# A change to a kernel

A Trainium2 kernel in raw Bass. Each change is traced through the code before it is run; then its result is given, and at the end why.

## The inputs

From the reference program:

~~~python
kernel_name = 'mk_prb_d2_jaxref_r8_0b889a'
~~~

The reference program's inputs, by name, type and shape:

~~~text
L0_attn_x: float32 [4, 512, 256]
L0_attn_Wz: float32 [256, 256]
L0_attn_bz: float32 [256]
L0_attn_Wn: float32 [256, 256]
L0_attn_bn: float32 [256]
L0_ffn_router_w: float32 [8, 256]
L0_ffn_gate_w: float32 [8, 256, 176]
L0_ffn_up_w: float32 [8, 256, 176]
L0_ffn_down_w: float32 [8, 176, 256]
L0_ffn_s_gate_w: float32 [256, 352]
L0_ffn_s_gate_b: float32 [352]
L0_ffn_s_up_w: float32 [256, 352]
L0_ffn_s_up_b: float32 [352]
L0_ffn_s_down_w: float32 [352, 256]
L0_ffn_s_down_b: float32 [256]
L1_attn_W_DKV_w: float32 [64, 256]
L1_attn_W_DKV_b: float32 [64]
L1_attn_W_UK_w: float32 [2048, 64]
L1_attn_W_UK_b: float32 [2048]
L1_attn_W_UV_w: float32 [2048, 64]
L1_attn_W_UV_b: float32 [2048]
L1_attn_W_KR_w: float32 [64, 128]
L1_attn_W_KR_b: float32 [64]
L1_attn_W_DQ_w: float32 [192, 256]
L1_attn_W_DQ_b: float32 [192]
L1_attn_W_UQ_w: float32 [2048, 192]
L1_attn_W_UQ_b: float32 [2048]
L1_attn_W_QR_w: float32 [64, 128]
L1_attn_W_QR_b: float32 [64]
L1_attn_W_O_w: float32 [256, 2048]
L1_attn_W_O_b: float32 [256]
L1_ffn_w_router: float32 [8, 256]
L1_ffn_wg: float32 [8, 640, 256]
L1_ffn_wu: float32 [8, 640, 256]
L1_ffn_wd: float32 [8, 256, 640]
L1_ffn_sg: float32 [2, 640, 256]
L1_ffn_su: float32 [2, 640, 256]
L1_ffn_sd: float32 [2, 256, 640]
~~~

## The kernel

This version passes the check below. Parts that the changes do not touch are left out, as marked.

~~~python
from contextlib import ExitStack
import concourse.bass as bass
from concourse import mybir
F32 = mybir.dt.float32
F32R = mybir.dt.float32r
I32 = mybir.dt.int32
U32 = mybir.dt.uint32
ALU = mybir.AluOpType
ACT = mybir.ActivationFunctionType
AX = mybir.AxisListType
P = 128
BATCH, SEQ, DIM = 4, 512, 256
TOKENS = BATCH * SEQ
NT = TOKENS // P
TPC = SEQ // P
KD = DIM // P
E = 8
# ... lines 18 to 36 left out
    def sb(self, name, shape, dt=F32):
        t = self.stack.enter_context(self.nc.sbuf_tensor(name, shape, dt))
        return t
# ... lines 40 to 107 left out
def norm_route_tensor(pe, G, n, ps):
# ... lines 109 to 132 left out
    pe.matmul(ps[:, 6, 0:P], G.ones[:, :], flat, start=True, stop=True).then_inc(n.rank_done, 1)
    pe.wait_ge(n.ranks_read, 1)
def norm_route_scalar(act, G, n, ps, softmax):
    act.wait_ge(n.varp_ready, 1)
    act.activation(n.std[:, :], n.varp[:, :], ACT.Sqrt).then_inc(n.std_ready, 1)
    for g in range(PAIRS):
        act.wait_ge(n.tr_done, g + 1)
        act.activation(G.xT_hi[:, :, g * 256:(g + 1) * 256],
                       ps[:, g % 4, :].rearrange("p (k c) -> p k c", k=KD), ACT.Copy).then_inc(n.hi_done, 1)
    for i in range(BATCH):
        act.wait_ge(n.logitsT_done, i + 1)
        act.activation(n.logitsT[:, i * SEQ:(i + 1) * SEQ], ps[0:E, 4 + i, :], ACT.Copy).then_inc(n.logitsT_up, 1)
# ... lines 145 to 150 left out
def norm_route_vector(dve, G, n, ps, x, x_landed, softmax):
# ... lines 152 to 155 left out
    dve.tensor_tensor(n.rw_lo[:, :, :], n.rw[:, :, :], n.rw_hi[:, :, :], ALU.subtract).then_inc(n.rw_split, 1)
# ... lines 157 to 172 left out
    for t in range(NT):
        dve.tensor_scalar(n.xn[:, t, :], x[:, t, :], n.mv[:, t, 0:1], n.rstd[:, t:t + 1],
                          ALU.subtract, ALU.mult).then_inc(n.xn_ready, 1)
    for g in range(PAIRS):
        dve.wait_ge(n.tr_done, g + 1)
        dve.wait_ge(n.hi_done, g + 1)
        dve.tensor_tensor(G.xT_lo[:, :, g * 256:(g + 1) * 256], ps[:, g % 4, :].rearrange("p (k c) -> p k c", k=KD),
                          G.xT_hi[:, :, g * 256:(g + 1) * 256], ALU.subtract).then_inc(n.lo_done, 1)
    wide = [P, NT, E]
    def each(a):
        return a.unsqueeze(2).to_broadcast(wide)
    if softmax:
# ... lines 185 to 187 left out
        dve.tensor_tensor(n.probs[:, :, :], lg, each(n.rmax[:, :]), ALU.subtract).then_inc(n.rmax_ready, 1)
# ... lines 189 to 243 left out
def scatter_gpsimd(pool, G, n, sorted_x):
    for r in range(TOPK):
        pool.wait_ge(n.slots_ready, r + 1)
        for t in range(NT):
            pool.wait_ge(n.xn_ready, t + 1)
            pool.indirect_dma_start(sorted_x[:, :], bass.IndirectOffsetOnAxis(ap=G.slot[:, r, t:t + 1], axis=0),
                                    n.xn[:, t, :], None).then_inc(n.scattered, 16)
class Routed:
    def __init__(self, c, L, hidden, rows, banks):
        self.L, self.I, self.rows, self.n = L, hidden, rows, hidden // rows
# ... lines 254 to 261 left out
        self.hT = c.sb(f"hT{L}", [rows, 2, self.n * P])
# ... lines 263 to 285 left out
def rsync(sp, R, sorted_x, sorted_y, first):
    def load(i, k):
# ... lines 288 to 291 left out
        sp.dma_start(R.xg[:, k % 2, :], sorted_x[bass.ds(row, P), :]).then_inc(R.x_in[k % 2], 16)
    def store(i, k):
# ... lines 294 to 296 left out
        sp.dma_start(sorted_y[bass.ds(row, P), :], R.y[:, k % 2, :]).then_inc(R.y_stored[k % 2], 16)
# ... lines 298 to 310 left out
def rtensor(pe, G, R, W, ps, eid_ready, weights_landed):
    wide, down0 = 2 * R.I, KD * 2 * R.I
    def x_transposes(i, k):
# ... lines 314 to 316 left out
        for d in range(KD):
            last = pe.transpose(ps[:, 4, d * P:(d + 1) * P], R.xg[:, k % 2, d * P:(d + 1) * P], G.ident[:, :])
        last.then_inc(R.x_tr, 1)
    def expert(i, k):
        t = 2 * i + k
        return pe.value_load(G.eid[0:1, bass.ds(t, 1)], min_val=0, max_val=E - 1)
    def gate_up(i, k):
        e = expert(i, k)
        at = pe.snap(e * R.stride)
# ... lines 326 to 329 left out
        for b in range(R.banks):
            for d in range(KD):
                last = pe.matmul(ps[:, R.gates[k % 2] + b, 0:R.width], R.xT[:, k % 2, d * P:(d + 1) * P],
                                 W[:, bass.ds(at + (d * wide + b * R.width), R.width)],
                                 start=(d == 0), stop=(d == KD - 1))
        last.then_inc(R.gu_done, 1)
    def h_transposes(i, k):
# ... lines 337 to 339 left out
        for c in range(R.n):
            last = pe.transpose(ps[0:R.rows, 5 + c // 4, (c % 4) * P:(c % 4) * P + P],
                                R.h[:, c * R.rows:(c + 1) * R.rows], G.ident[:, :])
        last.then_inc(R.h_tr, 1)
    def down(i, k):
        e = expert(i, k)
        at = pe.snap(e * R.stride)
# ... lines 347 to 349 left out
        for c in range(R.n):
            last = pe.matmul(ps[:, 7, 0:DIM], R.hT[:, k % 2, c * P:(c + 1) * P],
                             W[0:R.rows, bass.ds(at + (down0 + c * DIM), DIM)], start=(c == 0), stop=(c == R.n - 1))
# ... lines 353 to 371 left out
def rscalar(act, R, ps):
    gw = R.banks // 2 if R.banks > 1 else 1
    def x_up(i, k):
        act.wait_ge(R.x_tr, 2 * i + (k + 1))
        act.activation(R.xT[:, k % 2, :], ps[:, 4, 0:DIM], ACT.Copy).then_inc(R.x_up, 1)
# ... lines 377 to 382 left out
    def y_up(i, k):
# ... lines 384 to 386 left out
        act.activation(R.y[:, k % 2, :], ps[:, 7, 0:DIM], ACT.Copy).then_inc(R.y_up, 1)
# ... lines 388 to 401 left out
def rvector(dve, R, ps):
    gw = R.banks // 2 if R.banks > 1 else 1
    def h(i, k):
# ... lines 405 to 409 left out
        dve.tensor_tensor(dst, up, s, ALU.mult).then_inc(R.h_done, 1)
    def h_up(i, k):
        dve.wait_ge(R.h_tr, 2 * i + (k + 1))
        n = min(R.n, 4)
        if R.n > 4:
            dve.tensor_copy(R.hT[:, k % 2, 4 * P:R.n * P], ps[0:R.rows, 6, 0:(R.n - 4) * P])
        dve.tensor_copy(R.hT[:, k % 2, 0:n * P], ps[0:R.rows, 5, 0:n * P]).then_inc(R.h_up, 1)
# ... lines 417 to 422 left out
def gather_gpsimd(pool, G, R, sorted_y, first, second, gathered):
    for u in range(2):
        pool.wait_ge(R.y_stored[u], 16 * ((MAX_TILES + 1 - u) // 2))
    for t in range(NT):
        for r, dst in enumerate((first, second)):
            pool.indirect_dma_start(dst[:, t, :], None, sorted_y[:, :],
                                    bass.IndirectOffsetOnAxis(ap=G.slot[:, r, t:t + 1], axis=0)
                                    ).then_inc(gathered[t // TPC], 16)
def combine_vector(dve, G, acc, first, second, gathered, summed, added, g):
    dve.wait_ge(gathered[g], 16 * TOPK * TPC)
    dve.wait_ge(added, g + 2)
    for t in range(g * TPC, (g + 1) * TPC):
        dve.scalar_tensor_tensor(out=acc[:, t, :], in0=first[:, t, :], scalar=G.weight[:, 0, t:t + 1],
                                 in1=acc[:, t, :], op0=ALU.mult, op1=ALU.add).then_inc(summed, 1)
        dve.wait_ge(summed, 2 * t + 1)
        dve.scalar_tensor_tensor(out=acc[:, t, :], in0=second[:, t, :], scalar=G.weight[:, 1, t:t + 1],
                                 in1=acc[:, t, :], op0=ALU.mult, op1=ALU.add).then_inc(summed, 1)
class LoopChain:
    def __init__(self, engine, sem, i, per):
        self.engine, self.sem, self.i, self.per, self.k = engine, sem, i, per, 0
# ... lines 443 to 448 left out
def split_gpsimd(pool, raw, hi, lo, landed, steps, count):
# ... lines 450 to 453 left out
    pool.tensor_tensor(lo, raw, hi, ALU.subtract).then_inc(steps, 1)
    return count + 2
def make_constants(nc, c, G):
    G.ident = c.sb("ident", [P, P])
    G.tri = c.sb("tri", [P, P])
    G.upper = c.sb("upper", [P, P], F32R)
    G.ones = c.sb("ones", [P, P], F32R)
    G.fones = c.sb("fones", [P, NT])
    G.zeros = c.sb("zeros", [P, DIM])
    G.eiota_i = c.sb("eiota_i", [P, NT, E], I32)
    G.eiota = c.sb("eiota", [P, NT, E])
    G.mult_i = c.sb("mult_i", [P, NT], I32)
    G.mult128 = c.sb("mult128", [P, NT])
    G.tiota_i = c.sb("tiota_i", [1, MAX_TILES], I32)
    G.tiota = c.sb("tiota", [1, MAX_TILES])
    G.weight = c.sb("weight", [P, TOPK, NT])
    G.slot = c.sb("slot", [P, TOPK, NT], U32)
    G.eid = c.sb("eid", [1, MAX_TILES], I32)
    filled, made = c.sem("filled"), c.sem("made")
    with nc.Block() as block:
        @block.gpsimd
        def _(pool):
            pool.memset(G.ident[:, :], 0.0).then_inc(filled, 1)
            pool.memset(G.tri[:, :], 1.0).then_inc(filled, 1)
            pool.memset(G.ones[:, :].bitcast(F32), 1.0).then_inc(filled, 1)
# ... lines 479 to 484 left out
            pool.affine_select(out=G.ident[:, :], in_=G.ident[:, :], compare_op=ALU.not_equal, fill=1.0, base=0,
# ... lines 486 to 494 left out
def layer0(nc, G, ps, A, sorted_x, sorted_y, x_dram):
    with ExitStack() as stack:
        c = Ctx(nc, stack)
        hidden = c.sb("hidden", [P, (KD + len(S0)) * SEQ])
        h, hf = (hidden[:, a * SEQ:b * SEQ].rearrange("p (k c) -> p k c", k=b - a)
# ... lines 500 to 509 left out
        z, keep, s = (raw[:, i * KD * SEQ:(i + 1) * KD * SEQ].rearrange("p (k c) -> p k c", k=KD) for i in range(3))
# ... lines 511 to 514 left out
        sb = c.sb("sgu_b", [P, 2 * len(S0)])
        db, db_hi, db_lo = (c.sb(f"db_{s}", [1, DIM], d) for s, d in (("w", F32), ("hi", F32R), ("lo", F32R)))
        hs_hi, hs_lo = (c.sb(f"sh_{s}", [P, len(S0), SEQ], F32R) for s in ("hi", "lo"))
        x_landed = [c.sem(f"x_landed{i}") for i in range(BATCH)]
        (gw_in, gb_in, su_in, sd_in, sb_in, db_in, experts_in, zeroed, wsplit, gru_free, gru_mm, gates_done, gru_chain,
         gru_h, gate_done, up_done, silu_done, hf_done, hhi_done, hs_split, htr_done, down_done, bias_ready, summed) = (
            c.sem(f"{s}_0") for s in ("gw_in", "gb_in", "su_in", "sd_in", "sb_in", "db_in", "experts_in", "zeroed", "wsplit",
                              "gru_free", "gru_mm", "gates_done", "gru_chain", "gru_h", "gate_done", "up_done",
                              "silu_done", "hf_done", "hhi_done", "hs_split", "htr_done", "down_done", "bias_ready",
                              "summed"))
        gathered = [c.sem(f"gathered0_{g}") for g in range(BATCH)]
# ... lines 526 to 530 left out
        with nc.Block() as block:
            @block.sync
            def _(sp):
                for i in range(BATCH):
                    sp.dma_start(x[:, i * TPC:(i + 1) * TPC, :],
                                 x_dram[i * SEQ:(i + 1) * SEQ, :].rearrange("(t p) d -> p t d", p=P)
# ... lines 537 to 544 left out
                sp.dma_start(sorted_x.rearrange("(p a) d -> p a d", p=P),
                             G.zeros[:, :].unsqueeze(1).to_broadcast([P, MAX_TILES, DIM])).then_inc(zeroed, 16)
# ... lines 547 to 549 left out
            def _(pool):
# ... lines 551 to 556 left out
                gather_gpsimd(pool, G, R, sorted_y, first, second, gathered)
            @block.tensor
            def _(pe):
                norm_route_tensor(pe, G, n, ps)
                pe.wait_ge(wsplit, 8)
                def sequence(i):
                    pe.wait_ge(gru_free, i + 1)
                    for m in range(4):
                        for k in range(KD):
                            w2 = [w[:, k, m * P:(m + 1) * P] for w in (gw_hi, gw_lo)]
                            x2 = [a[:, k, bass.ds(SEQ * i, SEQ)] for a in (G.xT_hi, G.xT_lo)]
# ... lines 568 to 571 left out
                    for ci, rows in enumerate(S0):
                        if ci == 2:
                            pe.wait_ge(hf_done, 3 * i + 1)
                        for part, bank, done in ((0, GATE[ci], gate_done), (SI0, UP[ci], up_done)):
                            for k in range(KD):
                                w2 = [w[:, k, part + ci * P:part + ci * P + rows] for w in (su_hi, su_lo)]
                                x2 = [a[:, k, bass.ds(SEQ * i, SEQ)] for a in (G.xT_hi, G.xT_lo)]
                                for q, (a, b) in enumerate(split_passes(w2, x2)):
                                    last = pe.matmul(ps[0:rows, bank, :], a, b, start=(k == 0 and q == 0),
                                                     stop=(k == KD - 1 and q == 2))
                            last.then_inc(done, 1)
                    pe.wait_ge(gru_h, 2 * i + 2)
                    pe.wait_ge(hf_done, 3 * i + 2)
                    for j in range(TPC):
                        for e in range(KD):
                            last = pe.transpose(ps[:, 4 + j // 2, (j % 2) * DIM + e * P:(j % 2) * DIM + (e + 1) * P],
                                                h[:, e, j * P:(j + 1) * P], G.ident[:, :])
                    last.then_inc(htr_done, 1)
                    pe.wait_ge(hs_split, 3 * i + 3)
                    for j in range(TPC):
                        out = ps[:, j // 2, (j % 2) * DIM:(j % 2 + 1) * DIM]
                        pe.matmul(out, G.ones[0:1, :], db_hi[:, :], start=True, stop=False)
                        pe.matmul(out, G.ones[0:1, :], db_lo[:, :], start=False, stop=False)
                        for ci, rows in enumerate(S0):
                            h2 = [a[0:rows, ci, j * P:(j + 1) * P] for a in (hs_hi, hs_lo)]
                            w2 = [w[0:rows, ci, :] for w in (sd_hi, sd_lo)]
# ... lines 598 to 609 left out
            def _(act):
# ... lines 611 to 613 left out
                def sequence(i):
                    for e in range(KD):
                        act.wait_ge(gru_mm, 4 * i + (e + 1))
                        act.activation(z[:, e, :], ps[:, e, :], ACT.Sigmoid, bias=gb[:, e:e + 1]
                                       ).then_inc(gates_done, 1)
                        act.activation(keep[:, e, :], ps[:, e, :], ACT.Sigmoid, bias=gbn[:, e:e + 1], scale=-1.0
                                       ).then_inc(gates_done, 1)
                    for e in range(KD):
                        act.wait_ge(gru_mm, 4 * i + (e + 3))
                        act.activation(s[:, e, :], ps[:, KD + e, :], ACT.Sigmoid, bias=gb[:, KD + e:KD + e + 1]
                                       ).then_inc(gates_done, 1)
                    def silu(ci):
                        rows = S0[ci]
                        act.wait_ge(gate_done, 3 * i + (ci + 1))
                        act.activation(hf[0:rows, ci, :], ps[0:rows, GATE[ci], :], ACT.Silu,
                                       bias=sb[0:rows, ci:ci + 1]).then_inc(silu_done, 1)
                    def round_h(ci):
                        rows = S0[ci]
                        act.wait_ge(hf_done, 3 * i + (ci + 1))
                        act.activation(hs_hi[0:rows, ci, :], hf[0:rows, ci, :], ACT.Copy).then_inc(hhi_done, 1)
# ... lines 634 to 645 left out
            def _(dve):
# ... lines 647 to 650 left out
                dve.tensor_scalar(gbn[:, :], gb[:, 0:2], -1.0, None, ALU.mult).then_inc(bias_ready, 1)
                dve.tensor_scalar(gb05[:, :], gb[:, 2:4], 0.5, None, ALU.add).then_inc(bias_ready, 1)
                dve.wait_ge(bias_ready, 2)
                def sequence(i):
                    link = LoopChain(dve, gru_chain, i, 5)
                    def gru(e):
# ... lines 657 to 659 left out
                        link(dve.tensor_tensor(z[:, e, :], z[:, e, :], s[:, e, :], ALU.mult))
                        dve.tensor_tensor_scan(h[:, e, :], keep[:, e, :], z[:, e, :], 0.5, ALU.mult,
                                               ALU.add).then_inc(gru_h, 1)
                    def shared(ci):
                        rows = S0[ci]
                        dve.wait_ge(up_done, 3 * i + (ci + 1))
                        dve.wait_ge(silu_done, 3 * i + (ci + 1))
                        dve.scalar_tensor_tensor(out=hf[0:rows, ci, :], in0=ps[0:rows, UP[ci], :],
                                                 scalar=sb[0:rows, 3 + ci:4 + ci], in1=hf[0:rows, ci, :],
                                                 op0=ALU.add, op1=ALU.mult).then_inc(hf_done, 1)
                    def rest(ci):
                        rows = S0[ci]
                        dve.wait_ge(hhi_done, 3 * i + (ci + 1))
                        dve.tensor_tensor(hs_lo[0:rows, ci, :], hf[0:rows, ci, :], hs_hi[0:rows, ci, :],
                                          ALU.subtract).then_inc(hs_split, 1)
# ... lines 675 to 683 left out
                    link(dve.tensor_tensor(acc_flat[:, bass.ds(CHUNK * i, CHUNK)], ps_flat[:, 4 * 512:6 * 512],
                                           x_flat[:, bass.ds(CHUNK * i, CHUNK)], ALU.add))
                    dve.wait_ge(down_done, i + 1)
                    dve.tensor_tensor(acc_flat[:, bass.ds(CHUNK * i, CHUNK)], ps_flat[:, 0:2 * 512],
                                      acc_flat[:, bass.ds(CHUNK * i, CHUNK)], ALU.add).then_inc(gru_free, 1)
# ... lines 689 to 693 left out
                combine_vector(dve, G, G.acc, first, second, gathered, summed, gru_free, 0)
                sequence(EARLY + 1)
                for g in range(1, BATCH):
                    combine_vector(dve, G, G.acc, first, second, gathered, summed, gru_free, g)
def layer1_shared(nc, G, ps, A, sorted_x):
    with ExitStack() as stack:
        c = Ctx(nc, stack)
        n = NormRoute(c, 1)
        NC = I1 // C1
        wide, down0, stride = 2 * I1, KD * 2 * I1, KD * 2 * I1 + NC * DIM
        raw = c.sb("s1_raw", [P, stride])
        w_hi, w_lo = c.sb("s1_hi", [P, stride], F32R), c.sb("s1_lo", [P, stride], F32R)
        hf = c.sb("s1_h", [P, 2, SEQ])
        hs_hi, hs_lo = c.sb("s1_hs_hi", [P, NC, SEQ], F32R), c.sb("s1_hs_lo", [P, NC, SEQ], F32R)
# ... lines 708 to 711 left out
        half = stride // 2
        with nc.Block() as block:
# ... lines 714 to 736 left out
            def _(pe):
                norm_route_tensor(pe, G, n, ps)
                for j in range(NSH):
                    pe.wait_ge(wsplit, 2 + 2 * j)
                    with pe.Fori(j * BATCH, (j + 1) * BATCH) as i:
                        for ci in range(NC):
                            pe.wait_ge(hf_done, NC * i + (ci + 1))
                            for part, bank, done in ((0, 2 * (ci % 2), gate_done), (I1, 2 * (ci % 2) + 1, up_done)):
                                for k in range(KD):
                                    at = k * wide + part + ci * P
                                    w2 = [w[:, at:at + P] for w in (w_hi, w_lo)]
                                    x2 = [a[:, k, bass.ds(SEQ * i - SEQ * BATCH * j, SEQ)]
# ... lines 749 to 752 left out
                                last.then_inc(done, 1)
# ... lines 754 to 759 left out
            def _(act):
                norm_route_scalar(act, G, n, ps, False)
                for j in range(NSH):
                    if j > 0:
                        act.wait_ge(down_done, j * BATCH)
                        act.wait_ge(raw_in, 16 * (j + 1))
                        act.activation(w_hi[:, 0:half], raw[:, 0:half], ACT.Copy).then_inc(round_done, 1)
                        act.activation(w_hi[:, half:stride], raw[:, half:stride], ACT.Copy).then_inc(round_done, 1)
                    with act.Fori(j * BATCH, (j + 1) * BATCH) as i:
# ... lines 769 to 773 left out
                        def round_h(ci):
                            act.wait_ge(hf_done, NC * i + (ci + 3))
                            act.activation(hs_hi[:, ci, :], hf[:, ci % 2, :], ACT.Copy).then_inc(hhi_done, 1)
# ... lines 777 to 783 left out
            def _(dve):
# ... lines 785 to 787 left out
                for j in range(NSH):
                    if j > 0:
                        dve.wait_ge(round_done, 1)
                        dve.tensor_tensor(w_lo[:, 0:half], raw[:, 0:half], w_hi[:, 0:half], ALU.subtract
                                          ).then_inc(wsplit, 1)
                        dve.wait_ge(round_done, 2)
                        dve.tensor_tensor(w_lo[:, half:stride], raw[:, half:stride], w_hi[:, half:stride],
                                          ALU.subtract).then_inc(wsplit, 1)
                    with dve.Fori(j * BATCH, (j + 1) * BATCH) as i:
                        def product(ci):
                            dve.wait_ge(up_done, NC * i + (ci + 1))
                            dve.wait_ge(silu_done, NC * i + (ci + 1))
                            dve.tensor_tensor(hf[:, ci % 2, :], ps[:, 2 * (ci % 2) + 1, :], hf[:, ci % 2, :], ALU.mult
                                              ).then_inc(hf_done, 1)
                        def rest(ci):
                            dve.wait_ge(hhi_done, NC * i + (ci + 1))
                            dve.tensor_tensor(hs_lo[:, ci, :], hf[:, ci % 2, :], hs_hi[:, ci, :], ALU.subtract
# ... lines 805 to 811 left out
                        tiles = G.acc[:, bass.ds(TPC * i - TPC * BATCH * j, TPC), :]
# ... lines 813 to 838 left out
HEADS, HD = 16, 128
QC, KVC = 192, 64
QR = [96, 97]
HP = HEADS // 2
HALF = 2
SCALE = float(HD) ** -0.5
def attention(nc, G, ps, A, sorted_y, out_dram, stored):
    with ExitStack() as stack:
        c = Ctx(nc, stack)
        N_hi, N_lo = (c.sb(f"N_{s}", [QR[1], 2, HEADS * KVC], F32R) for s in ("hi", "lo"))
        U_hi, U_lo = (c.sb(f"U_{s}", [QR[1], 2, HEADS], F32R) for s in ("hi", "lo"))
        M = c.sb("M", [P, HP, DIM])
# ... lines 851 to 853 left out
        dk_hi, dk_lo = (c.sb(f"dk_{s}", [P, KD, 2 * KVC], F32R) for s in ("hi", "lo"))
        dq_b, dk_b = c.sb("dq_b", [QR[0], 2]), c.sb("dk_b", [P, 1])
        with ExitStack() as first:
            f = Ctx(nc, first)
            uq = f.sb("uq", [P, HEADS, QC + 1])
            uk = f.sb("uk", [P, HEADS, KVC + 1])
            uv = f.sb("uv", [P, HEADS, KVC])
            wo = f.sb("wo", [P, HEADS, DIM])
            uv_b, o_b = f.sb("uv_b", [P, HEADS]), f.sb("o_b", [1, DIM])
            dq, dk = f.sb("dq", [P, KD, QC]), f.sb("dk", [P, KD, 2 * KVC])
# ... lines 864 to 866 left out
        ckv = [c.sb(f"ckv_{s}", [P, TOKENS], F32R) for s in ("hi", "lo")]
        vall = c.sb("vall", [P, 2, NT, KVC], F32R)
# ... lines 869 to 871 left out
        G.U = (U_hi, U_lo)
        project_latents(nc, G, ps, cq, ckv, vall, v1, v0, qb, onesrow, obias, (dq_hi, dq_lo), (dk_hi, dk_lo), dq_b, dk_b)
        attend(nc, c, G, ps, sorted_y, out_dram, stored, (N_hi, N_lo), M, cq, ckv, vall, v1, v0, qb)
def absorb(nc, c, G, ps, A, N_hi, N_lo, U_hi, U_lo, M, obias, onesrow, dq_hi, dq_lo, dk_hi, dk_lo, dq_b, dk_b,
# ... lines 876 to 880 left out
    with nc.Block() as block:
# ... lines 882 to 895 left out
        def _(pool):
# ... lines 897 to 901 left out
            pool.tensor_tensor(dq_lo[:, :, :], dq[:, :, :], dq_hi[:, :, :], ALU.subtract).then_inc(dsplit, 1)
            pool.tensor_tensor(dk_lo[:, :, :], dk[:, :, :], dk_hi[:, :, :], ALU.subtract).then_inc(dsplit, 1)
            pool.wait_ge(dsplit, 2)
        @block.tensor
        def _(pe):
            pe.wait_ge(q_in, 32)
            for g in range(HEADS // GH):
                if g >= 2:
                    pe.wait_ge(n_lo, 2 * (g - 1))
                for ch in range(2):
                    rows, at = QR[ch], ch * QR[0]
                    for h in range(GH):
                        last = pe.matmul(ps[0:rows, 2 * (g % 2) + ch, h * (KVC + 1):(h + 1) * (KVC + 1)],
                                         uq[:, GH * g + h, at:at + rows], uk[:, GH * g + h, :], start=True, stop=True)
# ... lines 916 to 931 left out
        def _(act):
            for g in range(HEADS // GH):
                for ch in range(2):
                    act.wait_ge(n_mm, 2 * g + ch + 1)
                    src = ps[0:QR[ch], 2 * (g % 2) + ch, 0:GH * (KVC + 1)].rearrange("p (h c) -> p h c", h=GH)
                    dst = N_hi[0:QR[ch], ch, :].rearrange("p (h c) -> p h c", c=KVC)[:, GH * g:GH * (g + 1), :]
                    act.activation(dst, src[:, :, 0:KVC], ACT.Copy).then_inc(n_hi, 1)
                    act.activation(U_hi[0:QR[ch], ch, GH * g:GH * (g + 1)], src[:, :, KVC], ACT.Copy).then_inc(n_hi, 1)
        @block.vector
        def _(dve):
            for g in range(HEADS // GH):
                for ch in range(2):
                    dve.wait_ge(n_hi, 2 * (2 * g + ch + 1))
                    src = ps[0:QR[ch], 2 * (g % 2) + ch, 0:GH * (KVC + 1)].rearrange("p (h c) -> p h c", h=GH)
                    hi = N_hi[0:QR[ch], ch, :].rearrange("p (h c) -> p h c", c=KVC)[:, GH * g:GH * (g + 1), :]
                    lo = N_lo[0:QR[ch], ch, :].rearrange("p (h c) -> p h c", c=KVC)[:, GH * g:GH * (g + 1), :]
                    dve.tensor_tensor(U_lo[0:QR[ch], ch, GH * g:GH * (g + 1)], src[:, :, KVC],
                                      U_hi[0:QR[ch], ch, GH * g:GH * (g + 1)], ALU.subtract)
                    dve.tensor_tensor(lo, src[:, :, 0:KVC], hi, ALU.subtract).then_inc(n_lo, 1)
            for p in range(HP):
                dve.wait_ge(m_mm, p + 1)
                for r in range(2):
                    a, b = r * KVC, (r + 1) * KVC
# ... lines 955 to 959 left out
def project_latents(nc, G, ps, cq, ckv, vall, v1, v0, qb, onesrow, obias, dq, dk, dq_b, dk_b):
    with ExitStack() as stack:
        c = Ctx(nc, stack)
        (ob_mm, ob_up, ob_add, ckv_mm, cq_mm, ckv_hi, ckv_lo, cq_hi, cq_lo, ones_set, tr_mm, vall_hi, vall_lo, qbT_mm,
         qbT_up, qb_mm, qb_up) = (c.sem(f"{s}_pl") for s in (
             "ob_mm", "ob_up", "ob_add", "ckv_mm", "cq_mm", "ckv_hi", "ckv_lo", "cq_hi", "cq_lo", "ones_set", "tr_mm",
             "vall_hi", "vall_lo", "qbT_mm", "qbT_up", "qb_mm", "qb_up"))
        obias_all = c.sb("obias_all", [P, DIM])
        qbT = c.sb("qbT", [HEADS, 2, SEQ])
        def span(b):
            return slice(b * SEQ, (b + 1) * SEQ)
        with nc.Block() as block:
            @block.tensor
            def _(pe):
                def qb_transposes(a):
                    pe.wait_ge(qbT_up, a + 1)
                    for t in range(TPC):
                        last = pe.transpose(ps[:, 4 * (a % 2) + 1, t * HEADS:(t + 1) * HEADS],
                                            qbT[:, a % 2, t * P:(t + 1) * P], G.ident[0:HEADS, 0:HEADS])
                    last.then_inc(qb_mm, 1)
                pe.matmul(ps[:, 4, 0:DIM], onesrow[:, :], obias[:, :], start=True, stop=True).then_inc(ob_mm, 1)
                for b in range(BATCH + 1):
                    if b < BATCH:
# ... lines 983 to 990 left out
                        for w, cols, out, done in ((dk, slice(0, P), ps[:, bank + 2, :], ckv_mm),
                                                   (dq, slice(0, QR[0]), ps[0:QR[0], bank, :], cq_mm),
                                                   (dq, slice(QR[0], QC), ps[0:QR[0], bank + 1, :], cq_mm)):
# ... lines 994 to 998 left out
                            last.then_inc(done, 1)
                    if b >= 1:
                        a, bank = b - 1, 4 * ((b - 1) % 2)
                        pe.wait_ge(ckv_lo, a + 1)
                        for part in range(2):
                            for t in range(TPC):
                                last = pe.transpose(ps[:, bank + 3 - part, t * P:(t + 1) * P],
                                                    ckv[part][:, a * SEQ + t * P:a * SEQ + (t + 1) * P].bitcast(F32),
                                                    G.ident[:, :])
                            last.then_inc(tr_mm, 1)
                        pe.wait_ge(cq_lo, 2 * a + 2)
                        pe.wait_ge(ones_set, 2 * a + 4)
# ... lines 1011 to 1020 left out
            def _(act):
                act.wait_ge(ob_mm, 1)
                act.activation(obias_all[:, :], ps[:, 4, 0:DIM], ACT.Copy).then_inc(ob_up, 1)
                for b in range(BATCH + 1):
                    if b < BATCH:
                        bank = 4 * (b % 2)
                        act.wait_ge(ckv_mm, b + 1)
                        act.activation(ckv[0][:, span(b)], ps[:, bank + 2, :], ACT.Identity, bias=dk_b[:, 0:1]
                                       ).then_inc(ckv_hi, 1)
                        act.wait_ge(cq_mm, 2 * b + 2)
                        for m in range(2):
                            act.activation(cq[0][0:QR[0], m, span(b)], ps[0:QR[0], bank + m, :], ACT.Identity,
                                           bias=dq_b[:, m:m + 1]).then_inc(cq_hi, 1)
                    if b >= 1:
                        a, bank = b - 1, 4 * ((b - 1) % 2)
                        act.wait_ge(tr_mm, 2 * a + 1)
                        act.activation(vall[:, 0, a * TPC:(a + 1) * TPC, :],
                                       ps[:, bank + 3, :].rearrange("p (t c) -> p t c", t=TPC)[:, :, 0:KVC], ACT.Copy
                                       ).then_inc(vall_hi, 1)
                        act.wait_ge(qbT_mm, a + 1)
                        act.activation(qbT[:, a % 2, :], ps[0:HEADS, bank, :], ACT.Copy).then_inc(qbT_up, 1)
            @block.vector
            def _(dve):
# ... lines 1044 to 1048 left out
                for b in range(BATCH + 1):
                    if b >= 2:
                        qb_copy(b - 2)
                    if b < BATCH:
                        bank = 4 * (b % 2)
                        dve.wait_ge(ckv_hi, b + 1)
                        dve.scalar_tensor_tensor(out=ckv[1][:, span(b)], in0=ps[:, bank + 2, :], scalar=dk_b[:, 0:1],
                                                 in1=ckv[0][:, span(b)], op0=ALU.add, op1=ALU.subtract
                                                 ).then_inc(ckv_lo, 1)
                        for m in range(2):
                            dve.wait_ge(cq_hi, 2 * b + (m + 1))
                            dve.scalar_tensor_tensor(out=cq[1][0:QR[0], m, span(b)], in0=ps[0:QR[0], bank + m, :],
                                                     scalar=dq_b[:, m:m + 1], in1=cq[0][0:QR[0], m, span(b)],
                                                     op0=ALU.add, op1=ALU.subtract).then_inc(cq_lo, 1)
                    if b >= 1:
                        a, bank = b - 1, 4 * ((b - 1) % 2)
                        dve.wait_ge(tr_mm, 2 * a + 2)
                        dve.tensor_copy(vall[:, 1, a * TPC:(a + 1) * TPC, :],
                                        ps[:, bank + 2, :].rearrange("p (t c) -> p t c", t=TPC)[:, :, 0:KVC]
                                        ).then_inc(vall_lo, 1)
                qb_copy(BATCH - 1)
            @block.gpsimd
            def _(pool):
                for i, (part, value) in enumerate(((v1[:, :, KVC:P], 1.0), (v0[:, :, KVC:P], 0.0))):
                    pool.memset(part.bitcast(F32), value).then_inc(ones_set, 1)
                    pool.wait_ge(ones_set, i + 1)
                pool.wait_ge(ob_up, 1)
                for b in range(BATCH):
                    pool.wait_ge(cq_mm, 2 * b + 2)
                    for part in range(2):
                        pool.memset(cq[part][QR[0]:QR[1], 1, span(b)].bitcast(F32), 1.0 - part).then_inc(ones_set, 1)
                        pool.wait_ge(ones_set, 2 * b + (part + 3))
                    tiles = G.acc[:, b * TPC:(b + 1) * TPC, :]
                    pool.tensor_tensor(tiles, tiles, obias_all[:, :].unsqueeze(1).to_broadcast([P, TPC, DIM]), ALU.add
                                       ).then_inc(ob_add, 1)
                    pool.wait_ge(ob_add, b + 1)
# ... lines 1085 to 1104 stand in the diff
    ROUTED = TOPK * TPC
    def heads(b, h):
        return HEADS * b + h
    def sequences(engine, step, tail):
        for s in range(LEAD):
            step(0, s, False)
        with engine.Fori(0, BATCH - 1) as b:
            for s in range(LEAD, HEADS + LEAD):
                step(b, s, False)
        for s in range(LEAD, HEADS + 1):
            step(BATCH - 1, s, True)
        tail(BATCH - 1)
    def begins(b):
        return isinstance(b, int) and b == 0
    def normalised(s):
        return ((s - 3) // 2, 0) if s % 2 else ((s - 4) // 2, 1)
    def nothing(b):
        pass
    with nc.Block() as block:
        @block.sync
        def _(sp):
            for b in range(BATCH):
                sp.wait_ge(oadd, 2 * b + 2)
                sp.dma_start(out_dram.rearrange("(t p) d -> p t d", p=P)[:, b * TPC:(b + 1) * TPC, :],
                             G.acc[:, b * TPC:(b + 1) * TPC, :]).then_inc(stored, 16)
            sp.wait_ge(stored, 16 * BATCH)
# ... lines 1131 to 1139 stand in the diff
                pool.wait_ge(inverted, 2 * HP * b + (2 * p + half + 1))
                cols = slice(half * HC, (half + 1) * HC)
                pool.tensor_tensor(O[:, p % HP, cols], num[:, p % 2, cols], den[:, p % 2, cols], ALU.mult
                                   ).then_inc(normed, 1)
            def step(b, s, last):
                k = s % HEADS
                if k == 0 and s < HEADS or s == HEADS and not last:
                    here = b + s // HEADS
                    if s == HEADS:
                        pool.wait_ge(summed, ROUTED * b + ROUTED)
                    pool.tensor_copy(index[:, :, :], G.slot[:, :, bass.ds(TPC * here, TPC)]).then_inc(fixed, 1)
                    pool.tensor_copy(wfix[:, :, :], G.weight[:, :, bass.ds(TPC * here, TPC)]).then_inc(fixed, 1)
                    pool.wait_ge(fixed, 2 * here + 2)
                if not (last and s + 1 >= HEADS):
                    make_diag(b, s + 1)
                if k < ROUTED and not (last and s >= HEADS):
                    r, j = k % TOPK, k // TOPK
                    pool.indirect_dma_start(rows[:, r, j, :], None, sorted_y[:, :],
                                            bass.IndirectOffsetOnAxis(ap=index[:, r, j:j + 1], axis=0)
                                            ).then_inc(gathered, 16)
                if s == HEADS + 3:
                    pool.wait_ge(op_mm, 2 * b + 1)
                if s >= 3:
                    normalise(b, s)
                if not (last and s >= HEADS):
                    pool.wait_ge(exps, 4 * HEADS * b + (4 * s + 4))
                    for i in range(2):
                        cols = slice(i * SEQ, (i + 1) * SEQ)
                        pool.tensor_tensor(p_lo[:, 1, cols], pf[:, 1, cols], p_hi[:, 1, cols], ALU.subtract
                                           ).then_inc(lo_b, 1)
                if s == HEADS + 3:
                    pool.wait_ge(op_mm, 2 * b + 2)
# ... lines 1172 to 1177 stand in the diff
        def _(pe):
            def q_proj(b, p, first=False):
                if not first:
                    pe.wait_ge(q_lo, heads(b, 2 * p))
                    if p == HP + 3:
                        pe.wait_ge(oadd, 2 * b + 2)
                here = b + p // HP
                for ch in range(2):
                    at = 2 * (p % HP) * KVC
                    n2 = [w[0:QR[ch], ch, at:at + 2 * KVC] for w in N]
                    c2 = [w[0:QR[ch], ch, bass.ds(SEQ * here, SEQ)] for w in cq]
                    for q, (u, v) in enumerate(split_passes(n2, c2)):
                        done = pe.matmul(ps[:, QB, :], u, v, start=(ch == 0 and q == 0), stop=(ch == 1 and q == 2))
                done.then_inc(qp_mm, 1)
            def maxima(b, h, half, first=False):
                if half == 0:
                    pe.wait_ge(q_lo, heads(b, h + 1))
                if not first:
                    pe.wait_ge(mx_done, 2 * HEADS * b + (2 * h + half))
                for i in range(2):
                    t = 2 * half + i
                    done = pe.matmul(ps[:, i, :], qs[:, h % 4, t * P:(t + 1) * P],
                                     ckv[0][:, bass.ds(SEQ * (b + h // HEADS), SEQ)], start=True, stop=True)
                done.then_inc(mx_mm, 1)
# ... lines 1202 to 1218 stand in the diff
                    if not first:
                        pe.wait_ge(drained, 2 * HEADS * b + 2 * h)
                    if h % HEADS == 0:
                        pe.wait_ge(v1_up, b + (h // HEADS + 1))
                        pe.wait_ge(v0_up, b + (h // HEADS + 1))
                    pe.wait_ge(lo_a, heads(b, h + 1))
                for i in range(HALF):
                    if half == 1:
                        pe.wait_ge(lo_b, 2 * HEADS * b + (2 * h + i + 1))
                    t, cols = HALF * half + i, slice(i * SEQ, (i + 1) * SEQ)
                    for q, (u, v) in enumerate(((v1, p_hi), (v1, p_lo), (v0, p_hi))):
                        done = pe.matmul(ps[:, PVB, :], u[:, t, :], v[:, half, cols],
                                         start=(t == 0 and q == 0), stop=(t == TPC - 1 and q == 2))
                if half == 1:
                    done.then_inc(pv_mm, 1)
            def output(b, half, last=False):
                pe.wait_ge(normed, 2 * HP * b + (2 * (HP - 1) + half + 1))
                pe.wait_ge(q_lo, heads(b, HEADS) if last else heads(b, HEADS + 6))
                if half == 1:
                    pe.wait_ge(oadd, 2 * b + 1)
                for i in range(2):
                    t = 2 * half + i
                    for p in range(HP):
                        done = pe.matmul(ps[:, QB, i * DIM:(i + 1) * DIM], O[:, p, t * P:(t + 1) * P], M[:, p, :],
                                         start=(p == 0), stop=(p == HP - 1))
                done.then_inc(op_mm, 1)
            def step(b, s, last):
                here, more, first = not (last and s >= HEADS), not (last and s + 1 >= HEADS), begins(b) and s == 0
                if more:
                    maxima(b, s + 1, 0)
                if not first:
                    values(b, s - 1, 0, begins(b) and s == 1)
                if here:
                    scores(b, s, 0, first)
                if more:
                    maxima(b, s + 1, 1)
                if not first:
                    values(b, s - 1, 1)
                if s == HEADS + 3:
                    output(b, 1)
                if here:
                    scores(b, s, 1, first)
                if s == HEADS + 2:
                    output(b, 0)
                if s % 2 == 1 and not (last and (s + 3) // 2 >= HP):
                    q_proj(b, (s + 3) // 2)
            def tail(b):
                output(b, 0, True)
                output(b, 1, True)
            q_proj(0, 0, True)
            q_proj(0, 1)
            maxima(0, 0, 0, True)
            maxima(0, 0, 1)
            sequences(pe, step, tail)
        @block.scalar
        def _(act):
            def q_up(b, p):
                act.wait_ge(qp_mm, HP * b + (p + 1))
# ... lines 1277 to 1282 stand in the diff
            def fix_values(here):
                act.activation(v1[:, :, 0:KVC], vall[:, 0, bass.ds(TPC * here, TPC), :].bitcast(F32), ACT.Copy
                               ).then_inc(v1_up, 1)
            def exponentials(b, s, half):
                src = ps[:, 2 + 2 * half:4 + 2 * half, :].rearrange("p b c -> p (b c)")
                if not (begins(b) and s == 0):
                    if half == 0:
                        act.wait_ge(lo_a, heads(b, s))
                    else:
                        act.wait_ge(lo_b, 2 * HEADS * b + 2 * s)
                act.activation(pf[:, half, :], src, ACT.Exp, scale=SCALE).then_inc(exps, 1)
                act.activation(p_hi[:, half, :], src, ACT.Exp, scale=SCALE).then_inc(exps, 1)
            def drain(b, h):
                p, at = h // 2, (h % 2) * KVC
                act.wait_ge(pv_mm, heads(b, h + 1))
                if h % 2 == 0 and not (begins(b) and p < 2):
                    act.wait_ge(normed, 2 * HP * b + 2 * (p - 1))
                act.activation(num[at:at + KVC, p % 2, :], ps[0:KVC, PVB, :], ACT.Copy).then_inc(drained, 1)
                act.activation(den[at:at + KVC, p % 2, :], ps[KVC:P, PVB, :], ACT.Copy).then_inc(drained, 1)
            def step(b, s, last):
                here = not (last and s >= HEADS)
                if here:
                    act.wait_ge(st_mm, 2 * HEADS * b + (2 * s + 1))
                    exponentials(b, s, 0)
                if not (begins(b) and s == 0):
                    drain(b, s - 1)
                if s == HEADS and not last:
                    fix_values(b + 1)
                if here:
                    act.wait_ge(st_mm, 2 * HEADS * b + (2 * s + 2))
                    if s == HEADS - 1 and not last:
                        fix_keys(b + 1)
                    exponentials(b, s, 1)
                if s % 2 == 1 and not (last and (s + 3) // 2 >= HP):
                    q_up(b, (s + 3) // 2)
            q_up(0, 0)
            q_up(0, 1)
            fix_keys(0)
            fix_values(0)
            sequences(act, step, nothing)
        @block.vector
        def _(dve):
            def q_rest(b, p):
                for r in range(2):
                    h = 2 * p + r
                    dve.wait_ge(q_hi, heads(b, h + 1))
# ... lines 1329 to 1335 stand in the diff
                dve.wait_ge(mx_mm, 2 * HEADS * b + (2 * h + half + 1))
                dve.tensor_reduce(mx[:, 2 * half:2 * half + 2], ps[:, 0:2, :], AX.X, ALU.max).then_inc(mx_done, 1)
            def row_shift(b, h):
                bias = qb[:, bass.ds(TPC * (b + h // HEADS), TPC), h % HEADS]
# ... lines 1340 to 1346 stand in the diff
                part = den[:, p % 2, half * HC:(half + 1) * HC]
                dve.reciprocal(part, part).then_inc(inverted, 1)
            def add_output(b, half):
                dve.wait_ge(op_mm, 2 * b + (half + 1))
                dve.wait_ge(summed, ROUTED * b + ROUTED)
                tiles = G.acc[:, bass.ds(TPC * b + 2 * half, 2), :].rearrange("p t d -> p (t d)")
                dve.tensor_tensor(tiles, ps[:, QB, :], tiles, ALU.add).then_inc(oadd, 1)
            def add_routed(b, k):
                r, j = k % TOPK, k // TOPK
                tile = G.acc[:, bass.ds(TPC * b + j, 1), :].rearrange("p a d -> p (a d)")
                dve.wait_ge(gathered, 16 * ROUTED * b + 16 * ROUTED)
                if r > 0:
                    dve.wait_ge(summed, ROUTED * b + k)
                dve.scalar_tensor_tensor(out=tile, in0=rows[:, r, j, :], scalar=wfix[:, r, j:j + 1], in1=tile,
                                         op0=ALU.mult, op1=ALU.add).then_inc(summed, 1)
            def step(b, s, last):
                here, more = not (last and s >= HEADS), not (last and s + 1 >= HEADS)
                if more:
                    row_max(b, s + 1, 0)
                if s == HEADS + 3:
                    add_output(b, 0)
                if s % 2 == 0 and s > 0 and not (last and (s + 2) // 2 >= HP):
                    q_rest(b, (s + 2) // 2)
                if s >= 3 and s % 2 == 1:
                    invert(b, s)
                if more:
                    row_max(b, s + 1, 1)
                    row_shift(b, s + 1)
                if s == HEADS and not last:
                    dve.wait_ge(pv_mm, heads(b, HEADS))
                    fix_values(b + 1)
                if here:
                    dve.wait_ge(exps, 4 * HEADS * b + (4 * s + 2))
                    dve.tensor_tensor(p_lo[:, 0, :], pf[:, 0, :], p_hi[:, 0, :], ALU.subtract).then_inc(lo_a, 1)
                if s >= 3 and s % 2 == 0:
                    invert(b, s)
                if s == HEADS - 1 and not last:
                    dve.wait_ge(st_mm, 2 * HEADS * b + 2 * HEADS)
# ... lines 1385 to 1412 left out
        G.acc = c.sb("acc", [P, NT, DIM])
        G.xT_hi = c.sb("xT_hi", [P, KD, TOKENS], F32R)
        G.xT_lo = c.sb("xT_lo", [P, KD, TOKENS], F32R)
# ... lines 1416 to 1424 left out
def kernel(**inputs):
# ... lines 1426 to 1429 left out
    def rows(w, p=P):
# ... lines 1431 to 1435 left out
    def padded(w):
        out = np.zeros((-(-w.shape[0] // P) * P, w.shape[1]), w.dtype)
        out[:w.shape[0]] = w
        return rows(out)
# ... lines 1440 to 1447 left out
    host = {
        "L0_router": rows(a["L0_ffn_router_w"].T),
        "gru_w": rows(np.concatenate([a["L0_attn_Wz"].T, a["L0_attn_Wn"].T], 1)),
        "gru_b": np.concatenate([cols(a["L0_attn_bz"]), cols(a["L0_attn_bn"])], 1),
        "s0_gu": rows(np.concatenate([a["L0_ffn_s_gate_w"], a["L0_ffn_s_up_w"]], 1)),
# ... lines 1453 to 1458 left out
    host.update({
        "L1_router": rows(a["L1_ffn_w_router"].T),
# ... lines 1461 to 1465 left out
        "uk": bias_column(a["L1_attn_W_UK_w"], a["L1_attn_W_UK_b"], KVC).transpose(1, 0, 2),
        "uv": a["L1_attn_W_UV_w"].reshape(HEADS, HD, KVC).transpose(1, 0, 2),
        "wo": a["L1_attn_W_O_w"].reshape(DIM, HEADS, HD).transpose(2, 1, 0),
        "dq": rows(a["L1_attn_W_DQ_w"].T),
        "dk": rows(np.concatenate([a["L1_attn_W_DKV_w"].T] * 2, 1)),
# ... lines 1471 to 1485 left out
    return r.results[0]["out"].reshape(BATCH, SEQ, DIM)
~~~

## The check

Each version is built for the chip and then run in the instruction-level simulator with its race detector on. The run must end, and the outputs must be finite and agree with the reference within bounds. A version can fail by a data race, a semaphore race, a deadlock, NaN or inf, wrong values, a read of memory that it has not written, or a refusal by the build. The simulator fills memory that was never written with NaN and refuses most reads of bytes that still belong to an earlier tile.

## Change 1, to the kernel above

~~~diff
--- before.py
+++ after.py
@@ -1085,20 +1085,21 @@
 def attend(nc, c, G, ps, sorted_y, out_dram, stored, N, M, cq, ckv, vall, v1, v0, qb):
     ckc = [c.sb(f"ckc_{s}", [P, SEQ], F32R) for s in ("hi", "lo")]
     qs = c.sb("qs", [P, 4, SEQ], F32R)
-    mx, full, shift = c.sb("mx", [P, TPC]), c.sb("full", [P, TPC]), c.sb("shift", [P, 2, TPC])
-    diag = c.sb("diag", [P, 2, TPC, P], F32R)
+    mx, full, shift = c.sb("mx", [P, TPC]), c.sb("full", [P, TPC]), c.sb("shift", [P, 2, 2 * TPC])
+    q2 = c.sb("q2", [P, 4, SEQ], F32R)
     pf = c.sb("pf", [P, 2, HALF * SEQ])
     p_hi, p_lo = c.sb("p_hi", [P, 2, HALF * SEQ], F32R), c.sb("p_lo", [P, 2, HALF * SEQ], F32R)
     num, den = c.sb("num", [P, 2, SEQ]), c.sb("den", [P, 2, SEQ])
     O = c.sb("O", [P, HP, SEQ])
     index, wfix = c.sb("index", [P, TOPK, TPC], U32), c.sb("wfix", [P, TOPK, TPC])
     rows = c.sb("rows", [P, TOPK, TPC, DIM])
-    (ckc_hi, ckc_lo, v1_up, v0_up, qp_mm, q_hi, q_lo, mx_mm, mx_done, full_done, shift_done, diag_done, st_mm,
-     exps, lo_a, lo_b, pv_mm, drained, inverted, normed, op_mm, oadd, fixed, gathered, summed) = (
+    (ckc_hi, ckc_lo, v1_up, v0_up, qp_mm, q_hi, q_twice, q_lo, mx_mm, mx_done, full_done, shift_done, diag_done, st_mm,
+     exps, lo_a, lo_b, pv_mm, drained, inverted, normed, op_mm, oadd, ones_set, fixed, gathered,
+     summed) = (
          c.sem(f"{s}_at") for s in (
-             "ckc_hi", "ckc_lo", "v1_up", "v0_up", "qp_mm", "q_hi", "q_lo", "mx_mm", "mx_done", "full_done",
+             "ckc_hi", "ckc_lo", "v1_up", "v0_up", "qp_mm", "q_hi", "q_twice", "q_lo", "mx_mm", "mx_done", "full_done",
              "shift_done", "diag_done", "st_mm", "exps", "lo_a", "lo_b", "pv_mm", "drained", "inverted", "normed",
-             "op_mm", "oadd", "fixed", "gathered", "summed"))
+             "op_mm", "oadd", "ones_set", "fixed", "gathered", "summed"))
     QB, PVB = 6, 7
     LEAD = 4
     HC = SEQ // 2
@@ -1131,9 +1132,11 @@
         @block.gpsimd
         def _(pool):
             def make_diag(b, h):
-                pool.wait_ge(shift_done, heads(b, h + 1))
-                pool.tensor_tensor(diag[:, h % 2, :, :], G.ident[:, :].unsqueeze(1).to_broadcast([P, TPC, P]),
-                                   shift[:, h % 2, :].unsqueeze(2).to_broadcast([P, TPC, P]), ALU.mult
+                pool.wait_ge(shift_done, 2 * HEADS * b + (2 * h + 2))
+                wide = [KVC, 2 * TPC, KVC]
+                pool.tensor_tensor(q2[KVC:P, h % 4, :].rearrange("p (g c) -> p g c", g=2 * TPC),
+                                   G.ident[KVC:P, KVC:P].unsqueeze(1).to_broadcast(wide),
+                                   shift[KVC:P, h % 2, :].unsqueeze(2).to_broadcast(wide), ALU.mult
                                    ).then_inc(diag_done, 1)
             def normalise(b, s):
                 p, half = normalised(s)
@@ -1172,6 +1175,8 @@
             def tail(b):
                 normalise(b, HEADS + 1)
                 normalise(b, HEADS + 2)
+            pool.memset(ckc[1][KVC:P, :].bitcast(F32), 1.0).then_inc(ones_set, 1)
+            pool.wait_ge(ones_set, 1)
             make_diag(0, 0)
             sequences(pool, step, tail)
         @block.tensor
@@ -1202,17 +1207,18 @@
             def scores(b, h, half, first=False):
                 if half == 0:
                     pe.wait_ge(diag_done, heads(b, h + 1))
+                    pe.wait_ge(q_twice, heads(b, h + 1))
                     if h % HEADS == 0:
                         pe.wait_ge(ckc_hi, b + (h // HEADS + 1))
                         pe.wait_ge(ckc_lo, b + (h // HEADS + 1))
+                        if begins(b) and h == 0:
+                            pe.wait_ge(ones_set, 1)
                 if not first:
                     pe.wait_ge(exps, 4 * HEADS * b + (4 * (h - 1) + 2 * half + 2))
                 for i in range(HALF):
                     t, out = HALF * half + i, ps[:, 2 + 2 * half + i, :]
                     pe.matmul(out, ckc[0][:, t * P:(t + 1) * P], qs[:, h % 4, :], start=True, stop=False)
-                    pe.matmul(out, ckc[1][:, t * P:(t + 1) * P], qs[:, h % 4, :], start=False, stop=False)
-                    done = pe.matmul(out, G.ones[:, :], diag[:, h % 2, :, :].rearrange("p t c -> p (t c)"),
-                                     start=False, stop=True)
+                    done = pe.matmul(out, ckc[1][:, t * P:(t + 1) * P], q2[:, h % 4, :], start=False, stop=True)
                 done.then_inc(st_mm, 1)
             def values(b, h, half, first=False):
                 if half == 0:
@@ -1277,6 +1283,10 @@
                 for r in range(2):
                     act.activation(qs[0:KVC, (2 * p + r) % 4, :], ps[r * KVC:(r + 1) * KVC, QB, :],
                                    ACT.Copy).then_inc(q_hi, 1)
+                act.wait_ge(q_hi, heads(b, 2 * p + 2))
+                at = 2 * p % 4
+                act.activation(q2[0:KVC, at:at + 2, :], qs[0:KVC, at:at + 2, :].bitcast(F32), ACT.Copy
+                               ).then_inc(q_twice, 2)
             def fix_keys(here):
                 act.activation(ckc[0][:, :], ckv[0][:, bass.ds(SEQ * here, SEQ)].bitcast(F32), ACT.Copy
                                ).then_inc(ckc_hi, 1)
@@ -1329,7 +1339,7 @@
                     dve.tensor_tensor(qs[KVC:P, h % 4, :], ps[r * KVC:(r + 1) * KVC, QB, :],
                                       qs[0:KVC, h % 4, :], ALU.subtract).then_inc(q_lo, 1)
             def fix_keys(here):
-                dve.tensor_copy(ckc[1][:, :], ckv[1][:, bass.ds(SEQ * here, SEQ)]).then_inc(ckc_lo, 1)
+                dve.tensor_copy(ckc[1][0:KVC, :], ckv[1][0:KVC, bass.ds(SEQ * here, SEQ)]).then_inc(ckc_lo, 1)
             def fix_values(here):
                 dve.tensor_copy(v0[:, :, 0:KVC], vall[:, 1, bass.ds(TPC * here, TPC), :]).then_inc(v0_up, 1)
             def row_max(b, h, half):
@@ -1340,7 +1350,10 @@
                 dve.wait_ge(mx_done, 2 * HEADS * b + (2 * h + 2))
                 dve.tensor_tensor(full[:, :], mx[:, :], bias, ALU.add).then_inc(full_done, 1)
                 dve.wait_ge(full_done, heads(b, h + 1))
-                dve.tensor_tensor(shift[:, h % 2, :], bias, full[:, :], ALU.subtract).then_inc(shift_done, 1)
+                for half in range(2):
+                    rows = slice(half * KVC, (half + 1) * KVC)
+                    dve.tensor_tensor(shift[KVC:P, h % 2, :].rearrange("p (t g) -> p t g", g=2)[:, :, half],
+                                      bias[rows, :], full[rows, :], ALU.subtract).then_inc(shift_done, 1)
             def invert(b, s):
                 p, half = normalised(s)
                 dve.wait_ge(drained, 2 * HEADS * b + 4 * (p + 1))
~~~

### Trace

1. Hunks in order.
- Allocations: `shift` grows from [P,2,4] to [P,2,8]; `diag` [P,2,4,128] is replaced by `q2` [P,4,512] F32R; new semaphores `q_twice`, `ones_set`.
- `make_diag` (GpSimd): waits `shift_done >= 32b+2h+2`, writes `q2[64:128, h%4, :]` from `ident[64:128, 64:128]` and `shift[64:128, h%2, :]`.
- GpSimd prologue: memset of `ckc[1][64:128, :]` to 1.0, increments `ones_set`.
- `scores` (PE): waits `q_twice`, and `ones_set` on the first head; three matmuls become two, banks 2 to 5.
- `q_up` (ScalarE): waits `q_hi`, copies `qs[0:64, at:at+2, :]` to `q2[0:64, at:at+2, :]`, `q_twice` += 2.
- `fix_keys` (VectorE): copies partitions 0:64 only.
- `row_shift` (VectorE): two subtractions into `shift[64:128]`, `shift_done` += 1 each.

2. Arithmetic. `dk` is `W_DKV.T` concatenated twice, so `ckv` rows 0:64 and 64:128 carry the same latent. `qs` holds q_hi on 0:64 and q_lo on 64:128. The old sum was k_hi·(q_hi+q_lo) + k_lo·(q_hi+q_lo) + shift. The new second matmul gives k_lo·q_hi from rows 0:64 plus the column sum of `q2[64:128]`. Only k_lo·q_lo, a product of two residuals, is dropped.
Column 128t+64·half+c falls in group g = 2t+half. `make_diag` puts `shift[64+c, slot, g]` at partition 64+c of that column and zeros elsewhere. `row_shift` writes `(t g)` index 2t+half at partition 64+c from `bias[64·half+c, t] - full[64·half+c, t]`, which is query 128t+64·half+c. Column and query agree.

3. Operand legality. In `row_shift`, half 0 reads both SBUF inputs from partition 0 and writes from partition 64; half 1 reads both from 64. The Trainium skill, "VectorE: DVE Perf Modes", states that the back end compares the start partitions of the SBUF inputs of `tensor_tensor` and refuses a mismatch, and that the hang needs two inputs starting in different quadrants. The two inputs match in each instruction. The output moved by 64 partitions has the form of the printed `q_rest` line, which reads `qs[0:KVC]` and writes `qs[KVC:P]`. `make_diag` has inputs and output all on 64:128, SBUF only, shape [64,8,64]. The memset goes through `.bitcast(F32)` like `G.ones`. The name `rows` in `row_shift` is a local and leaves `rows` of `add_routed` untouched. Space grows by 8192−4096+32 bytes per partition; the total cannot be formed.

4. `shift_done` counts. Each `row_shift` now adds 2. After head h of sequence b the value is 2(16b+h+1) = 32b+2h+2: 2 for (0,0), 34 for (0,16), 128 for (3,15). This equals the wait, so both halves are complete. No other printed wait uses it. The two writes hit even and odd elements, disjoint. Is `shift[h%2]` overwritten while `make_diag(h-2)` reads it? `row_shift(h)` waits `mx_done` 2h+2, behind `maxima(h,1)` in PE step h−1, which follows `scores(h-1,0)` and its wait `diag_done >= h`. Closed.

5. `q_twice` and the `q_hi` self-wait. `q_up(b,p)` brings `q_hi` to 16b+2p+2, the value waited for, so the read of `qs[0:64]` follows both writes. `q_twice` becomes 16b+2p+2. `scores(h)` waits 16b+h+1: for h=0 it waits 1 and the single increment jumps 0→2; for h=1 it waits 2; for h=2 it waits 3, met by 2→4. One instruction crosses each value. `at` is 0 for even p, 2 for odd p, matching h%4.
Deadlock? `q_up(p)` is issued in ScalarE step s=2p−3, and `scores(2p)` comes at PE step 2p. `q_proj(p)` is issued at the end of PE step 2p−3 and needs only earlier `q_lo`. The prologue `q_up(0,0)`, `q_up(0,1)` serves heads 0 to 3. Last sequence: step 11 gives p=7, `q_twice` 64, and `scores(3,15)` waits 64. No cycle.

6. Reuse of `q2[0:64]`. `q_up(p)` overwrites slots read by `scores(2p-4)` and `scores(2p-3)`. For p=2: `q_up` waits `qp_mm >= 3`, raised by `q_proj(0,2)`, last in PE step 1, after `scores(1,1)`. ScalarE step 1 also waits `st_mm >= 4` before `q_up`, which is the completion of `scores(1,1)`. The reads are finished. The earlier write is ordered through `q_twice` → `scores` → `st_mm`.

7. Reuse of `q2[64:128, h%4]`. The previous reader is `scores(h-4)`. `make_diag(h)` runs in GpSimd step h−1, after step h−2 waited `exps >= 4(h-2)+4`, which follows `st_mm` for `scores(h-2,1)`. The Trainium skill, "TensorE: Matmul & The Clock Gate", states that matmuls start and end in program order, so `scores(h-4)` is complete. ScalarE and GpSimd write disjoint partitions of `q2`. Every byte of a slot is written before its first read: rows 0:64 under `q_twice`, rows 64:128 under `diag_done`.

8. `ckc[1]`. Rows 64:128 are set once; `pool.wait_ge(ones_set, 1)` and `pe.wait_ge(ones_set, 1)` order the first read, and nothing rewrites them. `begins(b) and h == 0` holds for the unrolled `step(0,0)`. Rows 0:64 remain under `ckc_lo`; the VectorE rewrite follows `dve.wait_ge(st_mm, 32b+32)`. The name `ones_set_at` differs from `ones_set_pl`.

9. PSUM bank QB = 6. `q_up` writes two ScalarE reads of bank 6: r=0 on partitions 0:64, r=1 on 64:128. `q_rest` reads `ps[r*KVC:(r+1)*KVC]` after `q_hi >= h+1`; for r=0 it overlaps only the r=1 copy, on other quadrants. The added copy touches SBUF only. It reads `qs[0:64]` while VectorE reads the same rows and writes `qs[64:128]`: read against read, and disjoint writes.

10. Removed wait coverage. The dropped matmuls carried no wait. `scores` still reads `qs[64:128]`; `maxima(h,0)` waits `q_lo >= h+1` earlier on the PE queue. Is the ScalarE read of `qs[0:64]` ordered before the overwrite by `q_up(p+2)`? That copy raises `q_twice`, `scores(2p)` waits on it, and ScalarE waits the matching `st_mm` before `q_up(p+2)`. Ordered. The accumulation group is start=True then start=False with stop=True, on one bank, all 128 partitions.

11. New neighbours in `row_shift`. Both subtractions read `full` after `full_done`. The next `row_shift` overwrites `full` after `mx_done` 2(h+1)+2. Is that behind the completion of both reads? `row_max(h+1,1)` waits `mx_mm` from `maxima(h+1,1)` in PE step h, after `scores(h,0)`, which waited `diag_done >= h+1`, itself behind `shift_done` 2h+2. Closed by that chain.

12. Weighing. No race, count mismatch or unwritten read was found, and the layout reproduces the shift per query. The remaining risks are the 4 KiB growth against an unknown total and the partition-shifted strided write. The riskiest new access is the ScalarE overwrite of `q2[0:64, at:at+2]` against earlier `scores` reads, closed by `act.wait_ge(st_mm, 2 * HEADS * b + (2 * s + 2))` and `qp_mm`. The version is expected to pass.

Verdict before the run: it passes the check (chance of passing: 82 in 100).

### Result

The version failed with a data race.

~~~text
RaceCondition: Serialization hazard (Pool instruction with Q7 core 0 reading SBUF partitions 64-79 then Pool instruction with Q7 core 4 reading SBUF partitions 64-79): the earlier instruction is Pool instruction #154 and engine Pool is only synchronized with Pool instructions through #153 when the current instruction issues; two Q7 cores both reading, or both writing, the same 16 SBUF partitions at the same time can corrupt data and hang the Pool engine (seen on trn2 hardware). Make the Pool engine wait for the earlier instruction's completion before it issues the current one.
Earlier instruction:
I-4779 :  PL TensorTensor wait:S[shift_done_at]>=2 out=[dt.float32r@q2_set+131072:[[2048, 64], [1, 512]]] in=[dt.float32@ident_set+8256:[[128, 64], [0, 8], [1, 64]], dt.float32@shift_set+1024:[[16, 64], [1, 8], [0, 64]]] op=AluOpType.mult  update:S[diag_done_at]++1
Current instruction:
I-4780 :  PL TensorCopy out=[dt.uint32@index_set:[[8, 128], [1, 8]]] in=[dt.uint32@slot_set:[[32, 128], [16, 2], [1, 4]]]  update:S[fixed_at]++1
~~~

## Trying a fix

The message names Pool #154, `make_diag(0, 0)`, and the `index` copy after it. The Q7 cores are counted from the operand's start partition. Change 1 starts `make_diag` at partition 64 (`KVC:P`), so core 0 serves 64-79; the copy starts at partition 0, so core 4 serves them. The preceding `ones_set` wait covers only through #153. The trace checked operand partitions, not this handover. The reverse handover is open too: `make_diag(b, s + 1)` follows the full-width `p_lo` subtractions of step s-1, whose `lo_b` Pool never awaits, and `shift_done` does not depend on that `lo_b`. A repair must wait on both sides of each `make_diag`. Waiting at its end and after the `lo_b` pair covers all steps; the copies already await `fixed`.

~~~diff
--- before.py
+++ after.py
@@ -1139,4 +1139,5 @@
                                    shift[KVC:P, h % 2, :].unsqueeze(2).to_broadcast(wide), ALU.mult
                                    ).then_inc(diag_done, 1)
+                pool.wait_ge(diag_done, heads(b, h + 1))
             def normalise(b, s):
                 p, half = normalised(s)
@@ -1171,4 +1172,5 @@
                         pool.tensor_tensor(p_lo[:, 1, cols], pf[:, 1, cols], p_hi[:, 1, cols], ALU.subtract
                                            ).then_inc(lo_b, 1)
+                    pool.wait_ge(lo_b, 2 * HEADS * b + (2 * s + 2))
                 if s == HEADS + 3:
                     pool.wait_ge(op_mm, 2 * b + 2)
~~~

Both waits name counts that Pool has already issued: `diag_done` reaches 16b+h+1 and `lo_b` reaches 32b+2s+2, so neither can deadlock. Each Q7 core runs its instructions in order, so completion of the second `lo_b` subtraction also covers the earlier `normalise`. Steps without `lo_b` work are followed by no `make_diag`. No memory is added. The remaining risk is a second fault, hidden because the run stopped so early, most likely in values or `q2` reuse. Chance of passing: 85 in 100.

The patched version failed with a data race.

~~~text
RaceCondition: Serialization hazard (Pool instruction with Q7 core 4 reading SBUF partitions 64-79 then Pool instruction with Q7 core 0 reading SBUF partitions 64-79): the earlier instruction completes at semaphore $157 >= 16 and engine Pool has only waited for $157 >= 0 when the current instruction issues; two Q7 cores both reading, or both writing, the same 16 SBUF partitions at the same time can corrupt data and hang the Pool engine (seen on trn2 hardware). Make the Pool engine wait for the earlier instruction's completion before it issues the current one.
Earlier instruction:
[cut]
~~~

### A second try, on top of the first

The first try's cause stands but its patch fell short: the handovers between compute instructions are closed, and a Pool DMA shows instead. The earlier instruction is cut, yet it completes at `$157 >= 16`, so likely it is the first routed gather, which adds 16 to `gathered`. That gather reads `index` from partition 0, which puts core 4 on 64-79. The next `make_diag` starts at 64 with core 0. The `lo_b` wait covers the subtractions after the gather, not the gather's own semaphore, of which Pool awaited 0. Steps with `k < ROUTED` all have this gap, including the next sequence's gathers at s of 16 to 19. Pool must await each gather's full count before the next `make_diag`; waiting after the `lo_b` pair leaves the aligned work between them unheld.

~~~diff
--- before.py
+++ after.py
@@ -1173,4 +1173,6 @@
                                            ).then_inc(lo_b, 1)
                     pool.wait_ge(lo_b, 2 * HEADS * b + (2 * s + 2))
+                    if k < ROUTED:
+                        pool.wait_ge(gathered, 16 * ROUTED * b + 16 * (ROUTED * (s // HEADS) + k + 1))
                 if s == HEADS + 3:
                     pool.wait_ge(op_mm, 2 * b + 2)
~~~

After step s below 8 the count is 128b+16(s+1); at s of 16 to 19 it is 128b+128+16(s-15). Each equals the increments issued so far, so the wait is exact, and its gather is already in flight, so no cycle arises. The gather is the only Pool DMA printed in `attend`, and the wait stands in the branch that contains all later `make_diag` predecessors. A fault beyond step 1, in reuse of `q2` or in values, could still show. Chance of passing: 85 in 100.

The patched version passed the check.

The pass confirms that the two compute waits and the `gathered` wait together cure the fault. The last diff added only the `gathered` wait, so its pass bears out the gather as the earlier instruction of the cut message. No run separated the two compute waits, and no chip ran the patched version. It gives up the overlap of a gather's transfer with the next `make_diag`. "must wait on both sides" and "must await each gather's full count" are too strong: keeping each partition group on one core would also do. "covers all steps" was false, and "all have this gap" overreaches: the last sequence issues no gather from s = 16. The branch of the last wait does not contain all predecessors of a later `make_diag`, since the copies, the gather and `normalise` stand outside it; it runs in every step that a `make_diag` follows, which is enough.

## Why change 1 failed

The rule comes from the message: two Q7 cores must not both read, or both write, the same 16 SBUF partitions at once, even in different tensors. The Trainium skill, "GPSIMD Engine Reference", warns that consecutive Pool instructions are no barrier between cores.

The gather's reads on the Q7 cores fall under it too, and the check takes the gather as finished only at its own semaphore's full count.

Before the change, `make_diag` covered all 128 partitions, so each group of 16 stayed with one core.

The trace in hindsight. No step looked at the GpSimd neighbours of `make_diag`, neither the copies and subtractions nor the gathers. Step 3 closed it with "`make_diag` has inputs and output all on 64:128, SBUF only", assuming that a start at partition 64 changes nothing on this engine. Step 7 ordered the instruction only against TensorE and ScalarE.

The printed code gave a sign. The memset of `ckc[1][KVC:P, :]` is followed by `pool.wait_ge(ones_set, 1)`, and the memset of `cq[part][QR[0]:QR[1], ...]` by a wait on `ones_set`. `make_diag(0, 0)` runs straight into a 128-partition `tensor_copy` with no such wait.

Step 12's "No race" is false, and the access it calls the riskiest, the ScalarE overwrite of `q2`, is not the one that failed. Step 5 says `q_proj` "needs only earlier `q_lo`", but it also waits on `oadd` when `p == HP + 3`.

To carry over. When a change moves the start partition of a GpSimd operand, as here from 0 to 64, list the GpSimd instructions before and after it, DMAs included. Where different Q7 cores would then both read, or both write, the same 16 partitions, even in different tensors, check that the engine waits for the earlier instruction's completion before it issues the later one.
